# A change to a kernel

A Trainium2 kernel in raw Bass. Each change is traced through the code before it is run; then its result is given, and at the end why.

## The inputs

From the reference program:

~~~python
kernel_name = 'mk_seq_preln_d1_jaxref_r8_d3a063'
~~~

The reference program's inputs, by name, type and shape:

~~~text
L0_attn_hidden_states: float32 [16, 256, 128]
L0_attn_attn_norm_w: float32 [128]
L0_attn_Wq: float32 [128, 64]
L0_attn_Wk: float32 [128, 64]
L0_attn_Wv: float32 [128, 128]
L0_attn_Wg: float32 [128, 128]
L0_attn_Wgk1: float32 [128, 16]
L0_attn_Wgk2: float32 [16, 64]
L0_attn_bgk2: float32 [64]
L0_attn_gnorm_w: float32 [32]
L0_attn_Wo: float32 [128, 128]
L0_attn_mlp_norm_w: float32 [128]
L0_attn_W_gate: float32 [128, 352]
L0_attn_W_up: float32 [128, 352]
L0_attn_W_down: float32 [352, 128]
L0_ffn_ew: float32 [6, 3]
L0_ffn_act_w: float32 [6]
L0_ffn_We: float32 [20, 128, 128]
L0_ffn_be: float32 [20, 128]
L0_ffn_Wq: float32 [6, 128, 128]
L0_ffn_Wk: float32 [6, 128, 128]
L0_ffn_Wv: float32 [6, 128, 128]
L0_ffn_Wo: float32 [6, 128, 128]
L0_ffn_ln_g: float32 [128]
L0_ffn_ln_b: float32 [128]
~~~

## The kernel

This version passes the check below. Parts that the changes do not touch are left out, as marked.

~~~python
from contextlib import ExitStack
import numpy as np
import concourse.bass as bass
from concourse import mybir
ALU = mybir.AluOpType
ACT = mybir.ActivationFunctionType
AX_X = mybir.AxisListType.X
F32 = mybir.dt.float32
F32R = mybir.dt.float32r
BF16 = mybir.dt.bfloat16
U32 = mybir.dt.uint32
P = 128
D = 128
BATCH, T = 16, 256
TILES = BATCH * T // P
# ... lines 16 to 25 left out
ITERS = TILES // TPI
BPI = TOK // T
NODES, MAX_PREV, EDGES = 6, 5, 20
H, DH = 8, 16
PAIRS = H // 2
KT = T // P
LIVE = 8
GROUPS = BATCH // LIVE
STEPS = NODES * LIVE * GROUPS
VW = 32
GCOL = 4
JH = H // 2
HALF = P // 2
PARTS = 3
KROWS = PARTS * DH
MROW = 3
# ... lines 42 to 58 stand in the diff
    for c in range(NODES):
        n = min(c + 1, MAX_PREV)
        s = c - n
        out.append(dict(e=(at + n - 1, at, at + n // 2), src=(c - 1, s, s + n // 2)))
        at += n
    return out
GRAPH = graph()
LOGS = "natural_log_exp_and_others"
def mlp_bank(m, j):
    first = 4 if isinstance(j, int) and j == ITERS - 1 else 6
    return first + (0, 1, 0, 0, 1, 1, 0, 1)[m]
def fold_bank(c):
    return (3, 0, 3, 0, 3, 7)[c]
class Event:
    def __init__(self, sem, place, events):
        self.sem, self.place, self.events = sem, place, events
    def at(self, n):
        return n * self.events + self.place
# ... lines 77 to 90 left out
def build(nc, a, consts, out):
    ds = bass.ds
    with ExitStack() as ctx:
# ... lines 94 to 97 left out
        bank = [ctx.enter_context(nc.psum_tensor(f"bank{n}", [P, 512], F32)) for n in range(8)]
# ... lines 99 to 106 left out
        outT = cst[:, C_MASK:C_MASK + 2 * T]
# ... lines 108 to 110 left out
        xT = sb("xT", [P, TILES * P])
# ... lines 112 to 120 left out
        w_res = sb("w_res", [P, NODES, D])
        w_fold = sb("w_fold", [P, NODES, 3, D])
        w_out = sb("w_out", [P, NODES, D])
        bcol = sb("bcol", [P, NODES, 3])
        nb5 = sb("nb5", [P, D])
        lng = sb("lng", [P, 2, D])
        scal = sb("scal", [P, NODES * 4])
        beT = sb("beT", [P, EDGES])[:, :]
        bprod = sb("bprod", [P, NODES, 4])[:, :, :]
        nb5w = sb("nb5w", [P, D])[:, :]
        st = [sb(f"st{r}", [P, JH, 2 * T], F32R) for r in range(STACKS)]
        hl = [sb(f"hl{n}", [P, 4, T], F32R) for n in range(2)]
        qk = [sb(f"qk{n}", [P, 2, T])[:, :, :] for n in range(2)]
        mxp = [sb(f"mxp{n}", [P, KT, 2, MROW, JH], BF16) for n in range(2)]
        mrows = [sb(f"mrows{n}", [MCOLS, T], BF16) for n in range(2)]
# ... lines 136 to 142 stand in the diff
            def carve(*dims, rows=P):
                n = int(np.prod(dims))
                v = region[0:rows, at[0]:at[0] + n]
                at[0] += n
                assert at[0] <= UW, at[0]
                if len(dims) == 2:
                    v = v.rearrange("p (a b) -> p a b", a=dims[0])
                elif len(dims) == 3:
                    v = v.rearrange("p (a b c) -> p a b c", a=dims[0], b=dims[1])
                return v
            return carve, at
        carve, used = carver()
        xn = carve(TPI, D)
        xs = carve(TPI)
        hh = carve(TPI, D)
# ... lines 158 to 191 left out
        carve, used = carver()
# ... lines 193 to 197 left out
        wqkv_raw = xT[:, 0:3 * NODES * D].rearrange("p (j c n) -> p j c n", j=3, c=NODES)
        wo_raw = xT[:, 18 * D:24 * D].rearrange("p (c n) -> p c n", c=NODES)
        weT = xT[:, 24 * D:30 * D].rearrange("p (b n) -> p b n", b=2)
        be_rows = xT[0:EDGES, 30 * D:31 * D]
        used[0] = first_end
        we_raw = carve(EDGES, D)
        wqk = carve(2 * NODES, D).rearrange("p (j c) n -> p j c n", j=2)
        carve, used = carver()
        probT = [carve(KT * H, T) for _ in range(2)]
        rec = carve(KT * H)
        ctxc = carve(T)
        ctxT = carve(T)
        fy = [carve(KT, D) for _ in range(FYS)]
        fyn = carve(KT, D)
        fst = carve(KT, 6)
        fag = carve(KT, 2)
        fmean = carve(KT)
        fr = carve(KT)
        frt = carve(3, KT)
        lag = [carve(KT, 2) for _ in range(LATE, BATCH)]
        lroot = [carve(KT) for _ in range(LATE, BATCH)]
# ... lines 219 to 225 stand in the diff
        mrest = carve(KT * 2 * JH)
        x1n = carve(TPI, D)
        st2 = carve(TPI, 6)
        mv2 = carve(TPI, 2)
        ve3 = carve(TPI)
        rr3 = carve(TPI)
        rt3 = carve(TPI)
        def names(text):
            return {n: sem(n) for n in text.split()}
        def chain(name, events):
            one, events = sem(name), events.split()
            return {e: Event(one, k + 1, len(events)) for k, e in enumerate(events)}
        L = names("x_first x_half x_in const_in wa_in gk_in wo_in mlp_in cols_in nodew_in wout_in scal_in ln_in")
        S = names("wa_ok we_t we_c fold_ps fold_ok be_c "
                  "bias_w wz_ok am0 pads_ok eps_ok one_ok ones_ok heads_ok scaled_ok prep_d")
# ... lines 241 to 257 left out
        S.update(chain("bias", "bias_ps bias_c bo_ps bo_ok bias_f nb_b nb_ps"))
# ... lines 259 to 262 left out
        stacked = [sem(f"stacked{r}") for r in range(STACKS)]
# ... lines 264 to 279 left out
        class Step:
            def __init__(self, n):
                self.n = n
                self.c, self.lb = n % (NODES * LIVE) // LIVE, n % LIVE
                self.f = n // (NODES * LIVE) * LIVE + self.lb
                self.last = self.c == NODES - 1
            def nodes(self):
                whole, rest = divmod(self.n, NODES * LIVE)
                return whole * (NODES - 1) * LIVE + min(rest + 1, (NODES - 1) * LIVE)
# ... lines 289 to 294 left out
        def at_slot(t, behind):
            return Step(t - behind) if 0 <= t - behind < STEPS else None
        def node_slots(body):
            for t in range(EARLY, STEPS + W_AT):
                body(*stages(t))
        def stages(t):
            return (t, *(at_slot(t, n) for n in (0, S_AT, M_AT, X_AT, D_AT, Z_AT, W_AT, V_AT)))
        def place(t, kind, k):
            return t * len(ORDER) + ORDER.index((kind, k))
        def holder(p):
            for q in range(p - len(RING), EARLY * len(ORDER) - 1, -len(RING)):
                kind, k = ORDER[q % len(ORDER)]
                n = at_slot(q // len(ORDER), S_AT if kind == "s" else X_AT)
                if n is not None:
                    return kind, n.n * UNITS + 2 * k
            return None
        def s_bank(s, k, e):
            if s.n + S_AT < EARLY:
                return bank[FIRST_RING[(2 * k + e) % len(FIRST_RING)]]
            return bank[RING[place(s.n + S_AT, "s", k) % len(RING)][e]]
        def x_bank(x, k, e):
            return bank[RING[place(x.n + X_AT, "x", k) % len(RING)][e]]
# ... lines 317 to 321 left out
        def ends(bb, c):
            at = bb * T + (c + 1) * CHUNK - 1
            return eb[0:QK, at:at + 1]
        def decay(bb, c):
            at = bb * T + (c + 1) * CHUNK - 1
# ... lines 327 to 351 left out
        def _(sp):
# ... lines 353 to 373 left out
            def stack(a):
                r, old = a.n % STACKS, at_slot(a.n, STACKS)
                if old is not None:
                    sp.wait_ge(B["x_ps"], old.n * UNITS + UNITS)
                for blk, (k, q) in enumerate(((K_HI, Q_HI), (K_HI, Q_LO), (K_LO, Q_HI))):
                    if blk == 0:
                        sp.wait_ge(B["hi_ok"], a.n + 1)
                    if blk == 1:
                        sp.wait_ge(B["lo_ok"], a.n + 1)
                    for s in range(2):
                        to = HALF * s + DH * blk
                        sp.dma_start(st[r][to:to + DH, :, :].bitcast(F32),
                                     hl[a.n % 2][HALF * s:HALF * s + HALF, k:q + 1:q - k, :].bitcast(F32))\
                            .then_inc(stacked[r], 16)
            def maxima_rows(m):
                old = at_slot(m.n, 2)
                if old is not None:
                    sp.wait_ge(B["x_ps"], old.n * UNITS + UNITS)
                else:
                    sp.wait_ge(S["ones_ok"], 3)
                sp.wait_ge(B["mt_ok"], m.n + 1)
                sp.dma_start(mst[m.n % 2][0:(2 * MROW - 1) * MSTEP + 1:MSTEP, :, :], mrows[m.n % 2][:, :]).then_inc(m_in[m.n % 2], 16)
# ... lines 396 to 403 stand in the diff
            for f in range(LATE, BATCH):
                for t in range(KT):
                    sp.wait_ge(E[f - LATE]["done"], t + 1)
                    sp.dma_start(out_d[f][:, t:t + 1, :], xall[:, f * KT + t:f * KT + t + 1, :]).then_inc(B["last_stored"], 16)
            sp.wait_ge(B["last_stored"], 16 * KT * (BATCH - LATE))
        @block.gpsimd
        def _(pool):
            pool.memset(ones[:, :], 1.0).then_inc(S["ones_ok"], 1)
            for n in range(2):
                pool.memset(mst[n][:, :, :], 0.0).then_inc(S["ones_ok"], 1)
            pool.dma_start(scal[:, 0:18], a["L0_ffn_ew"].rearrange("a b -> (a b)").partition_broadcast(P)).then_inc(L["scal_in"], 16)
            pool.dma_start(scal[:, 18:24], a["L0_ffn_act_w"].partition_broadcast(P)).then_inc(L["scal_in"], 16)
            pool.dma_start(lng[:, 0, :], a["L0_ffn_ln_g"].partition_broadcast(P)).then_inc(L["ln_in"], 16)
            pool.dma_start(lng[:, 1, :], a["L0_ffn_ln_b"].partition_broadcast(P)).then_inc(L["ln_in"], 16)
            pool.memset(eps_col[:, :], RMS_EPS).then_inc(S["eps_ok"], 1)
# ... lines 419 to 425 left out
            def first(f, i, k, j):
# ... lines 427 to 435 left out
                if f is None and i is None and k is not None:
                    split(stages(0)[1])
# ... lines 438 to 442 left out
                    pool.tensor_tensor(tiles, x2, tiles, ALU.add).then_inc(A["res_ok"], 1)
# ... lines 444 to 452 left out
            def split(a):
                to = hl[a.n % 2]
                old = at_slot(a.n, 2)
                if old is not None:
                    pool.wait_ge(stacked[old.n % STACKS], 96 * old.uses(STACKS))
                pool.wait_ge(B["qk_ok"], a.n + 1)
                pool.tensor_tensor(to[:, K_HI::Q_HI - K_HI, :], qk[a.n % 2], one_col[:, :].unsqueeze(2).to_broadcast([P, 2, T]), ALU.mult)\
# ... lines 460 to 467 left out
            def split_maxima(m):
                old = at_slot(m.n, 2)
                if old is not None:
                    pool.wait_ge(B["mt_ps"], old.n + 1)
# ... lines 472 to 483 left out
            def stack_heads():
                pool.wait_ge(L["nodew_in"], 16 * 6)
                for j in range(2):
                    for c in range(NODES):
# ... lines 488 to 492 left out
                for c in range(NODES):
# ... lines 494 to 496 left out
            def value_ones():
                pool.wait_ge(S["fold_ok"], NODES)
# ... lines 499 to 505 left out
            def phase(t, a, s, m, x, d, z, w, v):
                if m is not None:
                    split_maxima(m)
                if w is not None and w.last and w.f < LATE:
                    final_root(pool, w)
                if v is not None and v.last and v.f < LATE:
                    pool.wait_ge(B["off_ok"], v.f + 1)
                    final_scale(pool, v)
                if z is not None and z.c == 3:
                    last_offset(z)
                if a is not None:
                    split(a)
                if v is not None and v.last and v.f < LATE:
                    pool.wait_ge(B["out_ok"], v.f + 1)
                    pool.dma_start(out_d[v.f], xall[:, v.f * KT:v.f * KT + KT, :]).then_inc(B["out_stored"], 16)
            pool.wait_ge(L["ln_in"], 32)
            for t in range(1, EARLY):
                phase(*stages(t))
            node_slots(phase)
            pool.wait_ge(B["out_stored"], 16 * LATE)
        @block.scalar
        def _(act):
# ... lines 528 to 537 left out
            def first(f, i, k, j):
# ... lines 539 to 545 left out
                if draining:
                    gate_tanh(j, 0)
                    if k is not None:
                        phase(*stages(0))
                    gate_tanh(j, 1)
                    if k is None:
                        phase(*stages(2))
# ... lines 553 to 575 left out
                if i is not None:
                    act.wait_ge(A["g_ps"], i + 1)
                    act.activation(sg, bank[0][:, :], ACT.Tanh, scale=0.5).then_inc(A["eg_ok"], 1)
                if j is not None:
                    gate_tanh(j, 2)
                if k is not None:
                    act.wait_ge(A["nT_ps"], k + 1)
                    if j is not None:
                        act.wait_ge(A["up_ps"], j * MT + MT)
                    act.activation(nT, bank[5][:, :], ACT.Copy).then_inc(A["nT_ok"], 1)
                if f is not None:
                    act.wait_ge(A["hT_ps"], f + 1)
                    act.activation(hT, bank[2][:, :], ACT.Copy).then_inc(A["hT_ok"], 1)
                if f is None and i is None and k is not None:
                    phase(*stages(1))
                    return
# ... lines 592 to 597 stand in the diff
                    act.activation(za, za, ACT.Exp).then_inc(A["e_ok"].sem, 1)
                    act.wait_ge(A["e_ok"].sem, A["e_ok"].at(f))
                    act.activation(za, za, ACT.Ln, bias=1.0).then_inc(A["l_ok"].sem, 1)
                if i is not None:
                    act.wait_ge(A["o_ps"].sem, A["o_ps"].at(i))
                    act.activation(sq, bank[0][:, :], ACT.Square).then_inc(A["sq_ok"].sem, 1)
                    act.activation(osb, bank[0][:, :], ACT.Copy).then_inc(A["o_ok"].sem, 1)
                if j is not None:
                    inverse_root(ve3, rr3, j, "ve3_ok", "r3l", "r3a")
                if i is not None:
                    if isinstance(i, int) and i == 0:
                        act.wait_ge(S["we_t"], 1)
                        act.activation(beT, bank[6][:, 3 * D:3 * D + EDGES], ACT.Copy).then_inc(S["be_c"], 1)
                        transposed_weights(0)
                        transposed_weights(1)
                    act.wait_ge(S["eps_ok"], 1)
                    act.wait_ge(A["ms_ps"].sem, A["ms_ps"].at(i))
                    act.activation(sq, bank[5][:, :], ACT.Ln, bias=eps_col[:, 0:1]).then_inc(A["msl_ok"].sem, 1)
# ... lines 616 to 622 left out
            def inverse_root(v, r, n, ready, log, done, sems=A, scale=1.0, bias=0.0):
                act.wait_ge(sems[ready].sem, sems[ready].at(n))
                act.activation(r, v, ACT.Ln, scale=scale, bias=bias).then_inc(sems[log].sem, 1)
                act.wait_ge(sems[log].sem, sems[log].at(n))
                act.activation(r, r, ACT.Exp, scale=-0.5).then_inc(sems[done].sem, 1)
            def copy_qk(a):
                act.wait_ge(B["qk_ps"], a.n + 1)
                old = at_slot(a.n, 2)
                if old is not None:
                    act.wait_ge(B["lo_ok"], old.n + 1)
                act.activation(qk[a.n % 2][:, 0, :], bank[IN][:, 0:T], ACT.Identity, bias=bcol[:, a.c, 1:2])
                act.activation(qk[a.n % 2][:, 1, :], bank[IN][:, T:2 * T], ACT.Identity, bias=bcol[:, a.c, 0:1]).then_inc(B["qk_ok"], 1)
            def copy_xT(j, of):
                act.wait_ge(A["xT_ps"], j + 1)
                act.activation(xT[:, ds(j * TOK, TOK)], bank[of][:, :], ACT.Copy).then_inc(A["xT_ok"], 1)
# ... lines 638 to 643 left out
                act.wait_ge(S["we_t"], c + 1)
                if c >= 2:
                    act.wait_ge(S["fold_ps"], c - 1)
                act.activation(weT[:, c % 2, :], bank[6 + c % 2][:, 0:3 * D], ACT.Copy).then_inc(S["we_c"], 1)
            def later_weights():
                for c in range(2, NODES):
                    transposed_weights(c)
            def exps(x, k):
                g, kt = unit(k)
                for e in range(2):
                    u = x.n * UNITS + 2 * k + e
                    act.wait_ge(B["x_ps"], u + 1)
                    if x.n > 1 and k == 0 and e == 0:
                        act.wait_ge(B["pv_ok"], x.n - 1)
                    to = probT[x.n % 2][:, kt * H:kt * H + H, :].rearrange("p (j s) q -> p j s q", s=2)[:, 2 * g:2 * g + 2, e, :]
# ... lines 659 to 665 stand in the diff
                if m.n < VALS:
                    act.wait_ge(B["vones"], m.n + 1)
                v = vaug[m.n % VALS].rearrange("p k (h w) -> p k h w", w=VW)
                act.activation(v[:, :, :, 0:DH], bank[IN][:, 0:T].rearrange("p (k h d) -> p k h d", k=KT, h=H), ACT.Copy).then_inc(B["vals_ok"], 1)
            def copy_rows(m):
                act.wait_ge(B["mt_ps"], m.n + 1)
                old = at_slot(m.n, 2)
                if old is not None:
                    act.wait_ge(m_in[old.n % 2], 16 * old.uses(2))
                act.activation(mrows[m.n % 2][:, :], bank[IN][0:MCOLS, 0:P].bitcast(BF16), ACT.Copy).then_inc(B["mt_ok"], 1)
            def late_root(k):
                act.wait_ge(B["fag_ok"].sem, B["fag_ok"].at(LATE + k))
                act.activation(lroot[k], lag[k][:, :, 1], ACT.Ln, bias=eps_col[:, 0:1]).then_inc(E[k]["log"], 1)
                act.wait_ge(E[k]["log"], 1)
                act.activation(lroot[k], lroot[k], ACT.Exp, scale=-0.5).then_inc(E[k]["exp"], 1)
            def final_rows(z):
# ... lines 682 to 684 left out
                for t in range(KT):
                    n = act.activation(fyn[:, t, :], fy[z.f % FYS][:, t, :], ACT.Identity, scale=fr[:, t:t + 1], bias=fmean[:, t:t + 1])
                n.then_inc(B["fyn_ok"].sem, 1)
            def phase(t, a, s, m, x, d, z, w, v):
                if x is not None:
                    exps(x, 0)
                if w is not None and w.last and w.f < LATE:
                    if w.f > 0:
                        act.wait_ge(B["fyn_ok"].sem, B["fyn_ok"].at(w.f - 1))
                    inverse_root(fag[:, :, 1], fr, w.f, "fag_ok", "frl", "fra", B, bias=eps_col[:, 0:1])
                if z is not None and z.last and z.f >= LATE:
                    late_root(z.f - LATE)
                if t - 6 in TAILS:
                    copy_xT(TAILS[t - 6], IN)
                if m is not None:
                    copy_rows(m)
                if x is not None:
                    exps(x, 1)
                if t - 3 in TAILS:
                    inverse_root(ve3, rr3, TAILS[t - 3], "ve3_ok", "r3l", "r3a")
                if x is not None:
                    exps(x, 2)
                if a is not None:
                    copy_qk(a)
                if x is not None:
                    exps(x, 3)
                if d is not None and not d.last:
                    copy_node(d)
                if m is not None:
                    copy_vals(m)
                if w is not None and w.last and w.f < LATE:
                    final_rows(w)
            slots(act, first, {0: later_weights})
            act.preload_act_table_set(LOGS)
            node_slots(phase)
        @block.vector
        def _(dve):
            def scale_q(c):
                return scal[:, 3 * c:3 * c + 1]
            def first(f, i, k, j):
# ... lines 725 to 752 left out
                    scale_fold(4)
                    scale_fold(5)
                    biases()
                if e is not None:
                    newton(dve, ve3, rr3, rt3, e, "r3a", "r3b", "r3c", "rstd3_ok")
                if f is not None:
                    moments(bst, mv, f, "mv1")
                    dve.wait_ge(A["mv1"].sem, A["mv1"].at(f))
                    dve.tensor_scalar(ve[:, 0, :], mv[:, :, 1], LN_EPS, None, ALU.add)
                    dve.tensor_scalar(ve[:, 1, :], mv[:, :, 1], 1.0 + RMS_EPS, RMS_EPS * LN_EPS, ALU.mult, ALU.add).then_inc(A["ve_ok"].sem, 1)
                if e is not None:
                    dve.wait_ge(A["rstd3_ok"].sem, A["rstd3_ok"].at(e))
                    x1_rows(e, range(TPI))
                draining = f is None and i is None
                if draining:
# ... lines 768 to 778 stand in the diff
                    newton(dve, ve2, rr2, rt2, k, "r2a", "r2b", "r2c", "rstd2_ok")
                if i is not None:
                    scores(i, 0)
                    scores(i, 1)
                if j is not None and not draining:
                    silu_gate(j, 0)
                    silu_gate(j, 1)
                if f is not None:
                    newton(dve, ve, rr, rt, f, "ra", "rb", "rc", "rstd1_ok")
                    dve.wait_ge(A["rstd1_ok"].sem, A["rstd1_ok"].at(f))
                    if i is not None:
                        dve.wait_ge(A["xn_ok"], i + 1)
                    dve.tensor_tensor(xs, rr[:, 0, :], ve[:, 1, :], ALU.mult).then_inc(A["xa_ok"], 1)
                    dve.wait_ge(A["xa_ok"], f + 1)
                    dve.tensor_tensor(xs, xs, rr[:, 1, :], ALU.mult)
                    for t in range(TPI):
# ... lines 795 to 800 left out
                    dve.wait_ge(L["wo_in"], 16)
                    dve.tensor_scalar(wo[:, :], wo[:, :], cols[:, 2:3], 0.5, ALU.mult, ALU.mult)
                if j is not None and not draining:
                    times_up(j, 0)
                    times_up(j, 1)
                if i is not None:
                    dve.wait_ge(S["pads_ok"], 3)
                    dve.wait_ge(A["kv_ps"], i + 1)
                    for c in range(3):
                        dve.scalar_tensor_tensor(kvs[0:QK, 0, c, :], update(0, c), ends(0, c), state_mask, ALU.mult, ALU.mult)
                if j is not None:
                    silu_gate(j, 2)
                if i is not None:
                    for c in range(3):
                        n = dve.scalar_tensor_tensor(kvs[0:QK, 1, c, :], update(1, c), ends(1, c), state_mask, ALU.mult, ALU.mult)
                    n.then_inc(A["kvs_ok"].sem, 1)
# ... lines 817 to 824 stand in the diff
                if i is not None:
                    scores(i, 2)
                    scores(i, 3)
                if j is not None:
                    add_mlp(j)
                    if f is None and i is None:
                        return
                    x1_stats(j)
                    dve.wait_ge(A["bn2"].sem, A["bn2"].at(j))
                if f is not None:
                    dve.wait_ge(A["z_ps"], f + 1)
                    zps = bank[1][:, 0:TPI * QK].rearrange("p (t k) -> p t k", t=TPI)
                    dve.tensor_tensor(zb, zps, bgk[:, :].unsqueeze(1).to_broadcast([P, TPI, QK]), ALU.add).then_inc(A["zb_ok"].sem, 1)
                    dve.wait_ge(A["zb_ok"].sem, A["zb_ok"].at(f))
                    dve.scalar_tensor_tensor(za, zb, -1.0, zb, ALU.mult, ALU.min).then_inc(A["za_ok"].sem, 1)
                if j is not None:
# ... lines 841 to 861 left out
                dve.tensor_tensor(tiles, quads(mlp_bank(6, j)), tiles, ALU.add).then_inc(A["x1_ok"], 1)
# ... lines 863 to 893 left out
            def scores(i, t):
                dve.wait_ge(S["am0"], 1)
                dve.wait_ge(a_ps[t], i + 1)
                dve.copy_predicated(am[:, t, :], causal, bank[[4, 1][t % 2]][:, :]).then_inc(A["am_ok"], 1)
# ... lines 898 to 911 left out
            def scale_weights():
# ... lines 913 to 920 left out
                bp = bank[5][:, 0:3 * NODES].rearrange("p (c j) -> p c j", j=3)
                dve.tensor_tensor(bprod[:, :, 0:3], bp, ew, ALU.mult).then_inc(S["bias_c"].sem, 1)
            def biases():
                dve.wait_ge(S["bias_c"].sem, S["bias_c"].at(0))
                dve.tensor_scalar(bcol[:, :, 0:1], bprod[:, :, 0:1], float(DH) ** -0.5, None, ALU.mult)
                dve.tensor_copy(bcol[:, :, 1:2], bprod[:, :, 1:2])
                dve.wait_ge(S["be_c"], 1)
                for c in range(NODES):
# ... lines 929 to 932 left out
                dve.tensor_tensor(bcol[:, :, 2:3], bank[6][:, 64:64 + NODES].unsqueeze(2), scal[:, 18:24].unsqueeze(2), ALU.mult)\
# ... lines 934 to 936 left out
                dve.tensor_tensor(bcol[:, :, 2:3], bcol[:, :, 2:3], bprod[:, :, 3:4], ALU.add).then_inc(S["bias_f"].sem, 1)
                dve.wait_ge(S["bias_f"].sem, S["bias_f"].at(0))
                dve.tensor_copy(nb5w, bcol[:, NODES - 1, 2:3].to_broadcast([P, D])).then_inc(S["nb_b"].sem, 1)
# ... lines 940 to 942 left out
            def maxes(s, k, halves=(0, 1)):
                qt, g = unit(k)
                for e in halves:
                    dve.wait_ge(B["s_ps"], s.n * UNITS + 2 * k + e + 1)
                    old = at_slot(s.n, 2)
                    if old is not None and k == 0 and e == 0:
                        dve.wait_ge(B["mlo_ok"], old.n + 1)
                    to = (qt * 2 + e) * JH + 2 * g
                    dve.tensor_reduce(mx[s.n % 2][:, to:to + 2], s_bank(s, k, e)[:, :].rearrange("p (j k) -> p j k", j=2), AX_X, ALU.max,
                                      negate=True).then_inc(B["max_ok"], 1)
            def normalise(d):
                blocks = outT.rearrange("p (g b w) -> p g b w", g=2, w=VW)
                dve.wait_ge(B["pv_ok"], d.n + 1)
                dve.transpose(outT, bank[OUT][:, :]).then_inc(B["outT_ok"].sem, 1)
# ... lines 957 to 959 left out
                dve.tensor_tensor(ctxc.rearrange("p (b g d) -> p g b d", g=2, d=DH), blocks[:, :, :, 0:DH],
                                  rec.rearrange("p (g b) -> p g b", g=2).unsqueeze(3).to_broadcast([P, 2, T // VW, DH]), ALU.mult)\
# ... lines 962 to 967 left out
            def final_sum(z):
# ... lines 969 to 971 left out
                dve.tensor_tensor(fy[z.f % FYS], bank[OUT][:, T:2 * T].rearrange("p (t d) -> p t d", t=KT),
# ... lines 973 to 1024 left out
            def phase(t, a, s, m, x, d, z, w, v):
                if z is not None and z.last:
                    final_sum(z)
                if z is not None and z.last and z.f >= LATE:
                    late_stats(z.f - LATE)
                if s is not None:
                    maxes(s, 0)
                if s is not None:
                    maxes(s, 1)
                if d is not None:
                    normalise(d)
                if s is not None:
                    maxes(s, 2, (0,))
                if d is not None:
                    transpose_back(d)
                if z is not None and z.last and z.f < LATE:
                    final_stats(z)
                if s is not None:
                    maxes(s, 2, (1,))
                    maxes(s, 3)
                if z is not None and z.last and z.f >= LATE:
                    if z.f > LATE:
                        late_scale(z.f - 1 - LATE)
                    late_rows(z.f - LATE)
                    if z.n == STEPS - 1:
                        late_scale(z.f - LATE)
                if t in TAILS:
                    x1_stats(TAILS[t], (0, 1))
                if t - 1 in TAILS:
                    x1_stats(TAILS[t - 1], (2, 3))
                if t - 2 in TAILS:
                    dve.wait_ge(A["bn2"].sem, A["bn2"].at(TAILS[t - 2]))
                    x1_moments(TAILS[t - 2])
                if t - 3 in TAILS:
                    x1_norm(TAILS[t - 3], (0, 1))
                if t - 4 in TAILS:
                    x1_rows(TAILS[t - 4], (2, 3))
            slots(dve, first, {0: scale_weights, 2: last_bias})
            node_slots(phase)
        @block.tensor
        def _(pe):
# ... lines 1066 to 1078 left out
            def first(f, i, k, j):
# ... lines 1080 to 1084 left out
                if k is not None:
# ... lines 1086 to 1091 left out
                    if f is None and i is None:
                        project_qk(stages(0)[1])
# ... lines 1094 to 1108 left out
                if isinstance(i, int) and i == 1:
                    fold_products(4)
                    fold_products(5)
                    for c in range(NODES):
# ... lines 1113 to 1115 left out
                if i is not None:
# ... lines 1117 to 1122 left out
                    for t in range(TPI):
                        n = mm(bank[3][:, t * D:(t + 1) * D], keT[:, t, :], vsb[:, t, :])
                    n.then_inc(A["kv_ps"], 1)
                    if isinstance(i, int) and i == 0:
                        warm(4)
                    if isinstance(i, int) and i == 1:
                        pe.wait_ge(S["fold_ok"], NODES)
                        warm(4)
                if e is not None:
                    transpose_x1(e, 2)
                if k is not None and f is not None or i is not None and k is not None:
                    transpose_n(k)
                if i is not None:
                    for t in range(2, TPI):
                        pe.wait_ge(A["am_ok"], TPI * i + t - 1)
                        heads_scores(i, t)
# ... lines 1139 to 1151 stand in the diff
                    up(j, 2)
                if k is not None and f is None and i is None:
                    transpose_n(k)
                    project_qk(stages(1)[1])
                if f is not None:
                    pe.wait_ge(A["h_ok"], f + 1)
                    if e is not None:
                        pe.wait_ge(A["xT_ok"], e + 1)
                    for t in range(TPI):
                        n = pe.transpose(bank[2][:, t * P:(t + 1) * P], hh[:, t, :], ident)
# ... lines 1162 to 1171 stand in the diff
                    if isinstance(f, int) and f in (0, 1, 2):
                        warm(3)
                    pe.wait_ge(A["hT_ok"], f + 1)
                    if i is None:
                        pe.wait_ge(S["wz_ok"], 1)
                    else:
                        pe.wait_ge(A["am_ok"], TPI * i + TPI)
                    for t in range(TPI):
                        n = mm(bank[1][:, t * QK:(t + 1) * QK], hT[:, t * P:(t + 1) * P], wz[:, :])
                    n.then_inc(A["z_ps"], 1)
                if i is not None:
                    pe.wait_ge(A["sg_ok"], i + 1)
                    for t in range(TPI):
                        pe.wait_ge(A["am_ok"], TPI * i + t + 1)
                        for h in range(GH):
# ... lines 1187 to 1227 left out
                pe.wait_ge(A["n_ok"], k + 1)
                for t in range(TPI):
                    n = pe.transpose(bank[5][:, t * P:(t + 1) * P], nn[:, t, :], ident)
                n.then_inc(A["nT_ps"], 1)
            def mlp_out(j):
                pe.wait_ge(A["si_ok"], j * MT + MT)
                for m in range(MT):
                    if m == MT - 1:
                        pe.wait_ge(A["hid_ok"], j * MT + MT)
                    for t in range(TPI):
                        n = mm(bank[mlp_bank(6, j)][:, t * P:(t + 1) * P], hid[0:MROWS[m], m, t * P:(t + 1) * P], wd[0:MROWS[m], m, :],
                               start=(m == 0 and t == 0), stop=(m == MT - 1), skip=True)
                n.then_inc(A["y_ps"], 1)
            def transpose_x1(j, to):
                pe.wait_ge(A["xn2_ok"], j + 1)
                for t in range(TPI):
# ... lines 1244 to 1250 stand in the diff
                    pe.wait_ge(B["node_ok"], Step(a.n - LIVE).nodes())
                m = at_slot(a.n, M_AT)
                if a.c == 0:
                    pe.wait_ge(A["xT_ok"], a.f * T // TOK + 1)
                if a.n > 0:
                    pe.wait_ge(B["qk_ok"], a.n)
                if m is not None:
                    pe.wait_ge(B["mt_ok"], m.n + 1)
                    if m.n > 0:
                        pe.wait_ge(B["vals_ok"], m.n)
                mm(bank[IN][:, 0:T], w_fold[:, a.c, 1, :], source(a, g[1]))
                mm(bank[IN][:, T:2 * T], w_fold[:, a.c, 0, :], source(a, g[0])).then_inc(B["qk_ps"], 1)
            def project_v(m, a):
                if a is not None:
                    pe.wait_ge(B["qk_ok"], a.n + 1)
# ... lines 1266 to 1293 left out
            def fold_weights():
                pe.wait_ge(S["be_c"], 1)
                pe.wait_ge(A["msl_ok"].sem, A["msl_ok"].at(0))
                for b, nodes in enumerate(((0, 1), (2,), (3, 4), (5,))):
                    fold_products(b)
                    fold_transposes(b + 2)
                    for c in nodes:
                        for j in range(3):
                            e = GRAPH[c]["e"][j]
                            k = mm(bank[5][:, 3 * c + j:3 * c + j + 1], stacked_heads(j, c), beT[:, e:e + 1])
                k.then_inc(S["bias_ps"].sem, 1)
            def folded():
                pe.wait_ge(S["bo_ok"].sem, S["bo_ok"].at(0))
            def last_bias():
                pe.wait_ge(S["nb_b"].sem, S["nb_b"].at(0))
                mm(bank[6][:, 256:256 + D], nb5w, ident).then_inc(S["nb_ps"].sem, 1)
                pe.wait_ge(S["prep_d"], 1)
            def banks_free(t, kind, k, e):
                old = holder(place(t, kind, k))
                if old is None and t == EARLY:
                    pe.wait_ge(B["max_ok"], UNITS)
                elif old is None:
                    pe.wait_ge(A["x1_ok"], ITERS)
                elif old[0] == "s":
                    pe.wait_ge(B["max_ok"], old[1] + e + 1)
                else:
                    pe.wait_ge(B["exp_ok"], old[1] + e + 1)
            def scores(s, k):
                qt, g = unit(k)
                r = s.n % STACKS
                if k == 0:
                    pe.wait_ge(stacked[r], 96 * s.uses(STACKS))
                if s.n + S_AT < EARLY:
                    if 2 * k + 1 >= len(FIRST_RING):
                        pe.wait_ge(B["max_ok"], 2 * k + 2 - len(FIRST_RING))
                else:
                    for e in range(2):
                        banks_free(s.n + S_AT, "s", k, e)
                for n in range(2):
                    for e in range(2):
                        rows, j = slice(HALF * e, HALF * e + KROWS), 2 * g + n
                        i = mm(s_bank(s, k, e)[:, n * T:n * T + T], st[r][rows, j, T + qt * P:T + qt * P + P], st[r][rows, j, 0:T])
                        if n == 1:
                            i.then_inc(B["s_ps"], 1)
            def weights(x, k):
                g, kt = unit(k)
                r = x.n % STACKS
                if k == 0:
                    pe.wait_ge(m_in[x.n % 2], 16 * x.uses(2))
                for e in range(2):
                    rows = slice(HALF * e, HALF * e + HALF)
                    banks_free(x.n + X_AT, "x", k, e)
                    mm(x_bank(x, k, e)[:, :].rearrange("p (j q) -> p j q", j=2), ones[rows, :], mst[x.n % 2][rows, 2 * g:2 * g + 2, :], stop=False, skip=True)
                for n in range(2):
                    for e in range(2):
                        rows, j = slice(HALF * e, HALF * e + KROWS), 2 * g + n
                        i = mm(x_bank(x, k, e)[:, n * T:n * T + T], st[r][rows, j, kt * P:kt * P + P], st[r][rows, j, T:2 * T],
# ... lines 1351 to 1353 left out
            def transpose_maxima(m):
# ... lines 1355 to 1357 left out
                else:
                    pe.wait_ge(B["qk_ok"], M_AT)
# ... lines 1360 to 1363 left out
            def pv(d):
                pe.wait_ge(B["exp_ok"], d.n * UNITS + UNITS)
                pe.wait_ge(B["vals_ok"], d.n + 1)
                if d.n > 0:
                    old = Step(d.n - 1)
                    if old.last:
                        pe.wait_ge(B["fin_read"].sem, B["fin_read"].at(old.f))
                    else:
                        pe.wait_ge(B["node_ok"], old.nodes())
                for g in range(2):
                    for kt in range(KT):
                        for j in range(GCOL):
                            h = g * GCOL + j
                            k = mm(bank[OUT][32 * j:32 * j + 32, g * T:(g + 1) * T], vaug[d.n % VALS][:, kt, VW * h:VW * h + VW],
                                   probT[d.n % 2][:, kt * H + h, :], start=(kt == 0), stop=(kt == KT - 1), skip=True)
                k.then_inc(B["pv_ok"], 1)
            def residual(d):
                to, prev = bank[OUT], source(d, GRAPH[d.c]["src"][0])
                pe.wait_ge(B["outT_ok"].sem, B["outT_ok"].at(d.n))
                if not d.last:
                    mm(to[:, T:2 * T], w_res[:, d.c, :], prev, stop=False)
                else:
                    for t in range(KT):
                        mm(to[:, T + t * P:T + (t + 1) * P], prev[:, t * P:(t + 1) * P], w_res[:, d.c, :], start=(t == 0), stop=False, skip=True)
            def project(d):
                to = bank[OUT]
                pe.wait_ge(B["ctxT_ok"].sem, B["ctxT_ok"].at(d.n))
                if not d.last:
                    mm(to[:, T:2 * T], w_out[:, d.c, :], ctxT, start=False).then_inc(B["node_ps"].sem, 1)
                else:
                    for t in range(KT):
                        k = mm(to[:, T + t * P:T + (t + 1) * P], ctxT[:, t * P:(t + 1) * P], w_out[:, d.c, :], start=False, skip=True)
                    k.then_inc(B["node_ps"].sem, 1)
            def phase(t, a, s, m, x, d, z, w, v):
                def burst(xs, ss):
                    if x is not None:
                        for k in xs:
                            weights(x, k)
                    if s is not None:
                        for k in ss:
                            scores(s, k)
                burst((0,), (0, 1))
                if t - 6 in TAILS:
                    pe.wait_ge(B["vals_ok"], m.n)
                    transpose_x1(TAILS[t - 6], IN)
                if d is not None:
                    pv(d)
                if t - 6 in TAILS:
                    pe.wait_ge(A["xT_ok"], TAILS[t - 6] + 1)
                if m is not None:
                    transpose_maxima(m)
                burst((1, 2), (2,))
                if t in (EARLY, EARLY + 1):
                    warm(2, OUT)
                if a is not None:
                    project_qk(a)
                if d is not None:
                    residual(d)
                burst((3,), (3,))
                if t in (EARLY, EARLY + 1):
                    warm(2, OUT)
                if d is not None:
                    project(d)
                if m is not None:
                    project_v(m, a)
            slots(pe, first, {0: fold_weights, 1: folded, 2: last_bias})
            pe.wait_ge(S["ones_ok"], 4)
            node_slots(phase)
# ... lines 1432 to 1435 left out
def kernel(**inputs):
# ... lines 1437 to 1440 left out
    for name in _INS:
        v = np.ascontiguousarray(inputs[name])
        arrays[f"in_{name}"] = v
        aps[name] = nc.dram_tensor(f"in_{name}", v.shape, mybir.dt.from_np(v.dtype), kind="ExternalInput").ap()
    arrays["in_constants"] = constants()
    consts = nc.dram_tensor("in_constants", (P, C_END), F32, kind="ExternalInput").ap()
    out = nc.dram_tensor("out_0", (BATCH, T, D), F32, kind="ExternalOutput").ap()
# ... lines 1448 to 1450 left out
~~~

## The check

Each version is built for the chip and then run in the instruction-level simulator with its race detector on. The run must end, and the outputs must be finite and agree with the reference within bounds. A version can fail by a data race, a semaphore race, a deadlock, NaN or inf, wrong values, a read of memory that it has not written, or a refusal by the build. The simulator fills memory that was never written with NaN and refuses most reads of bytes that still belong to an earlier tile.

## Change 1, to the kernel above

~~~diff
--- before.py
+++ after.py
@@ -42,17 +42,18 @@
 MCOLS = 2 * MROW * JH
 MSTEP = 24
 UNITS = 8
-S_AT, M_AT, X_AT, D_AT, Z_AT, W_AT, V_AT = 2, 3, 4, 5, 6, 7, 8
+S_AT, M_AT, X_AT, D_AT, Z_AT, W_AT, V_AT = 3, 4, 5, 6, 7, 8, 9
 FYS = 3
 LATE = BATCH - 2
-STACKS = 5
+STACKS = 6
 VALS = 3
 FIRST_RING = (0, 1, 2)
 RING = ((4, 5), (0, 1), (2, 6))
 ORDER = (("x", 0), ("s", 0), ("s", 1), ("x", 1), ("x", 2), ("s", 2), ("x", 3), ("s", 3))
 IN, OUT = 3, 7
-EARLY = 3
+EARLY = 4
 TAILS = {8: ITERS - 2, 12: ITERS - 1}
+NODE_AT = (0, 1, 2, 3, 1)
 K_HI, Q_LO, K_LO, Q_HI = range(4)
 def graph():
     out, at = [], 0
@@ -136,7 +137,7 @@
         mst = [sb(f"mst{n}", [P, JH, T], BF16) for n in range(2)]
         ones = sb("ones", [P, P], BF16)
         identb = sb("identb", [P, P], BF16)
-        UW = 22760
+        UW = 20128
         region = sb("region", [P, UW])
         def carver():
             at = [0]
@@ -219,7 +220,7 @@
         lmean = [carve(KT) for _ in range(LATE, BATCH)]
         lhalf = [carve(KT) for _ in range(LATE, BATCH)]
         lrt = [carve(KT) for _ in range(LATE, BATCH)]
-        node = carve(LIVE, NODES - 1, T)
+        node = carve(LIVE, NODES - 2, T)
         used[0] = max(used[0], first_end)
         vaug = [carve(KT, H * VW) for _ in range(VALS)]
         mx = [carve(KT * 2 * JH) for _ in range(2)]
@@ -396,8 +397,8 @@
             def phase(t, a, s, m, x, d, z, w, v):
                 if m is not None:
                     maxima_rows(m)
-                if a is not None:
-                    stack(a)
+                if at_slot(t, 1) is not None:
+                    stack(at_slot(t, 1))
             for t in range(EARLY):
                 phase(*stages(t))
             node_slots(phase)
@@ -592,6 +593,7 @@
                 if i is not None or j is not None:
                     act.preload_act_table_set(LOGS)
                 if f is None and i is None:
+                    phase(*stages(3))
                     return
                 if f is not None:
                     act.wait_ge(A["za_ok"].sem, A["za_ok"].at(f))
@@ -659,7 +661,7 @@
                     act.activation(to, x_bank(x, k, e)[:, :].rearrange("p (j q) -> p j q", j=2), ACT.Exp).then_inc(B["exp_ok"], 1)
             def copy_node(z):
                 act.wait_ge(B["node_ps"].sem, B["node_ps"].at(z.n))
-                act.activation(node[:, z.lb, z.c, :], bank[OUT][:, T:2 * T], ACT.Identity, bias=bcol[:, z.c, 2:3])\
+                act.activation(node[:, z.lb, NODE_AT[z.c], :], bank[OUT][:, T:2 * T], ACT.Identity, bias=bcol[:, z.c, 2:3])\
                     .then_inc(B["node_ok"], 1)
             def copy_vals(m):
                 act.wait_ge(B["v_ps2"], m.n + 1)
@@ -768,11 +770,11 @@
                     silu_gate(j, 0)
                     silu_gate(j, 1)
                     if k is None:
-                        maxes(stages(2)[2], 0)
+                        maxes(stages(3)[2], 0)
                     times_up(j, 0)
                     times_up(j, 1)
                     if k is None:
-                        maxes(stages(2)[2], 1)
+                        maxes(stages(3)[2], 1)
                 if k is not None:
                     dve.wait_ge(A["ss_ok"].sem, A["ss_ok"].at(k))
                     dve.tensor_scalar(ve2, ss, 1.0 / D, RMS_EPS, ALU.mult, ALU.add).then_inc(A["ve2_ok"].sem, 1)
@@ -817,8 +819,8 @@
                 if j is not None:
                     times_up(j, 2)
                     if f is None and i is None and k is None:
-                        maxes(stages(2)[2], 2)
-                        maxes(stages(2)[2], 3)
+                        maxes(stages(3)[2], 2)
+                        maxes(stages(3)[2], 3)
                 if i is not None:
                     dve.wait_ge(A["eg_ok"], i + 1)
                     dve.scalar_tensor_tensor(sg, sg, 1.0, bank[0][:, :], ALU.add, ALU.mult).then_inc(A["sg_ok"], 1)
@@ -1139,13 +1141,13 @@
                 if j is not None:
                     last = f is None and i is None and k is None
                     if last:
-                        scores(stages(2)[2], 0)
+                        scores(stages(3)[2], 0)
                         project_qk(stages(2)[1])
                     for m in range(2):
                         pe.wait_ge(A["si_ok"], j * MT + m + 1)
                         up(j, m)
                     if last:
-                        scores(stages(2)[2], 1)
+                        scores(stages(3)[2], 1)
                     pe.wait_ge(A["hid_ok"], j * MT + 1)
                     gate(j, 2)
                     pe.wait_ge(A["hid_ok"], j * MT + 2)
@@ -1162,10 +1164,11 @@
                     n.then_inc(A["hT_ps"], 1)
                 if j is not None:
                     if last:
-                        scores(stages(2)[2], 2)
+                        scores(stages(3)[2], 2)
+                        project_qk(stages(3)[1])
                     mlp_out(j)
                     if last:
-                        scores(stages(2)[2], 3)
+                        scores(stages(3)[2], 3)
                     if f is None and i is None:
                         return
                 if f is not None:
@@ -1244,7 +1247,7 @@
                     n = pe.transpose(bank[to][:, t * P:(t + 1) * P], x1n[:, t, :], ident)
                 n.then_inc(A["xT_ps"], 1)
             def source(s, n):
-                return xT[:, s.f * T:s.f * T + T] if n < 0 else node[:, s.lb, n, :]
+                return xT[:, s.f * T:s.f * T + T] if n < 0 else node[:, s.lb, NODE_AT[n], :]
             def project_qk(a):
                 g = GRAPH[a.c]["src"]
                 if a.c > 0:
~~~

### Trace

1. The hunks, in order.
 - Constants: the stage offsets go to 3..9, `STACKS` to 6 and `EARLY` to 4, and `NODE_AT = (0, 1, 2, 3, 1)` is new.
 - `UW` falls from 22760 to 20128.
 - `node` gets 4 slots per lane.
 - SP: `stack` runs for `at_slot(t, 1)`.
 - ACT: `phase(*stages(3))` is added at the drain's end; `copy_node` writes through `NODE_AT`.
 - DVE: the drain maxes use `stages(3)[2]`.
 - PE: the drain scores use `stages(3)[2]`, and a `project_qk(stages(3)[1])` is added; `source` reads through `NODE_AT`.

2. Does node 4 overwrite node 1 while node 1 is still needed? `graph()` gives these src tuples: c=0 (-1,-1,-1), c=1 (0,-1,0), c=2 (1,-1,0), c=3 (2,-1,1), c=4 (3,-1,1), c=5 (4,0,2). Node 1 is last read as a source at c=4. Index 0 feeds q and the residual and index 1 feeds k in the printed lines; index 2 is left for v. For step n with c=4, v is projected at slot n+4. `copy_node` runs at slot n+6 after `node_ps`, which PE raises later in its own queue; the Trainium skill's TensorE page states that matmuls start and complete in program order. Node 5 reads slots 1, 0 and 2, holding nodes 4, 0 and 2. The sharing closes.

3. Does a node arrive in time? `project_qk(a)` waits `node_ok` at `Step(a.n - LIVE).nodes()`. Step n-8 is copied at slot n-2, and the read is at slot n. Step 8 (c=1) needs step 0, copied at slot 6: earlier than slot 8. Closed.

4. Space in `region`, in fp32 words. probT 8192, rec 16, ctxc and ctxT 512, fy 768, fyn 256 make 9744. fst, fag, fmean, fr and frt add 26, giving 9770. lag 8 and the four small late pairs 16 give 9794. node is 8·4·256 = 8192, giving 17986. vaug 1536 gives 19522, mx 32 gives 19554, mrest 16 gives 19570, x1n 512 gives 20082, st2 24, mv2 8 and ve3, rr3, rt3 12 give 20126. The limit is 20128, so it fits by 2 words. `first_end` comes from left-out lines and could raise this; nothing printed shows that. A new `st` buffer adds 4·512 = 2048 words per partition while `region` loses 2632, so the SBUF total falls.

5. SP moves `stack` one slot later. Step n is stacked at SP slot n+1 and scored at slot n+3. Buffer n%6 was last read by x of step n-6 at slot n-1, with `x_ps` waited on. Pool's `split(n)` waits for the stack of n-2, issued at SP slot n-1 after `maxima_rows(n-5)`, whose `mt_ok` belongs to the same slot n-1. No cycle appears. The early SP loop t=0..3 stacks steps 0, 1 and 2, and slot 4 stacks step 3.

6. The new drain `project_qk` of step 3. It waits `xT_ok` ≥ 3·256//512+1 = 2 and `qk_ok` ≥ 3. ACT gives the third `qk_ok` in `phase(*stages(2))`, after `gate_tanh(j, 1)` and before `gate_tanh(j, 2)`. m is None because 3-4 < 0. ACT's `copy_qk(3)` needs `qk_ps` 4 and `lo_ok` 2. Pool reaches split of step 1 without needing later stages. Bank 3 is free after `qk_ok` 3. No deadlock here.

7. Loop ends. `node_slots` covers t=4..103. z=95 is met at t=102, and v=93 (f=13, the last below `LATE`) at t=102. Closed. At t=14, `transpose_x1` waits `vals_ok` ≥ 10, which means steps 0..9, and step 9 was projected at slot 13. Closed.

8. `EARLY` also enters the bank ring. `place(t, kind, k)` is 8t plus the position in `ORDER`. Before, at t=3, s0 was place 25 (25%3=1, banks 0,1), s1 26 (banks 2,6), s2 29 (banks 2,6), s3 31 (banks 0,1). So the first slot stayed off banks 4 and 5. Now at t=4, s0 is place 33 (33%3=0, `RING[0]` = banks 4,5), s1 34 (banks 0,1), s2 37 (banks 0,1), s3 39 (banks 4,5). Who still uses banks 4 and 5 at that time?

9. The last MLP iteration, j=7, has `mlp_bank(6, 7)` = 4+0 = 4. PE's `mlp_out(j)` writes bank 4, and DVE's `add_mlp` reads it: `dve.tensor_tensor(tiles, quads(mlp_bank(6, j)), tiles, ALU.add).then_inc(A["x1_ok"], 1)`.

10. What does `scores(step 1, 0)` wait for at t=4? `banks_free(4, "s", 0, e)` calls `holder(33)`, whose loop is `range(30, 31, -3)`: empty, so None. With `t == EARLY` the branch taken is `pe.wait_ge(B["max_ok"], UNITS)`, i.e. 8. The branch that waits `A["x1_ok"]` for `ITERS` is skipped. In the earlier version banks 4,5 were first taken at t=4 (place 33, not `EARLY`), through the `x1_ok` branch.

11. Does `max_ok` = 8 imply that `add_mlp(7)` is done? DVE order in the last drain call is `times_up(j, 2)`, `maxes(stages(3)[2], 2)`, `maxes(stages(3)[2], 3)`, and then `add_mlp(j)`. The eighth `max_ok` can therefore fire before the bank 4 read is done.

12. Is there another order? After the drain's `scores(..., 3)`, PE returns, waits `ones_ok` 4, and enters t=4. x and d are None (4-5 and 4-6 are negative), so the burst goes straight to `scores(step 1, 0)`. Its other wait is `stacked[1]` ≥ 96, which rests on step 1's q/k copies and splits; these come from slots 1 and 2, upstream of this `add_mlp`. The visible `ones_ok` increments are Pool memsets; the fourth is left out. None of the printed waits depends on `x1_ok` 8.

13. So the matmul into `s_bank(step 1, 0, 0)` = bank 4 (columns 0..511, all partitions) can run while DVE reads the same bank for the last residual sum. The Trainium skill's PSUM page calls a TensorE write against a VectorE read on one bank and quadrant a `PSUM_COLLISION`, with no arbitration. The matmul may also overwrite the MLP result before it is added, so wrong values could follow.

14. Weighing: the node sharing, the space and the new drain projection close. The unordered bank 4 access does not depend on any left-out value, except an unlikely fourth `ones_ok` tied to `add_mlp`. Both instructions are released by the same `max_ok` event, so they are unordered on every schedule, and a race detector should meet this ahead of any comparison of outputs. The forecast is a data race on PSUM bank 4 at slot 4.

Verdict before the run: it fails with a data race (chance of passing: 5 in 100).

### Result

The version failed with a data race.

~~~text
PsumBankConflict: PSUM bank conflict (core 0): PE WRITE(bank4) and the earlier DVE READ(bank4) both use PSUM bank 4, partitions 0-31, and nothing orders them: the earlier instruction is DVE instruction #525 and engine PE is only synchronized with DVE instructions through #524.
Prior Instruction I-7041 : DVE TensorTensor wait:S[res_ok]>=8 out=[dt.float32@xall_set+3584:[[4096, 128], [1, 512]]] in=[dt.float32@bank4_set:[[512, 128], [1, 512]], dt.float32@xall_set+3584:[[4096, 128], [1, 512]]] op=AluOpType.add  update:S[x1_ok]++1
Current Instruction I-10592 :  PE Matmult wait:S[max_ok]>=8 out=[dt.float32@bank4_set:[[512, 128], [1, 256]]] in=[dt.float32r@st1_set:[[2048, 48], [1, 256]], dt.float32r@st1_set+256:[[2048, 48], [1, 128]]] start_tensor_calc=True stop_tensor_calc=True tile_size=(64, 128) tile_position=(0, 0) 
~~~

## Trying a fix

Steps 8 to 11 found it: the PE write of `bank4` waits `max_ok` 8, while `add_mlp` (DVE #525) reads it afterwards. Slot 4 must avoid banks 4 and 5; rotating `RING` restores the earlier sequence, without making the first scores wait `x1_ok`.

~~~diff
--- before.py
+++ after.py
@@ -49,5 +49,5 @@
 VALS = 3
 FIRST_RING = (0, 1, 2)
-RING = ((4, 5), (0, 1), (2, 6))
+RING = ((0, 1), (2, 6), (4, 5))
 ORDER = (("x", 0), ("s", 0), ("s", 1), ("x", 1), ("x", 2), ("s", 2), ("x", 3), ("s", 3))
 IN, OUT = 3, 7
~~~

At slot 4, places 33 and 39 now take banks 0 and 1, and 34 and 37 take 2 and 6, as slot 3 did before. Banks 4 and 5 first appear at place 41, slot 5, where `holder` gives None and `x1_ok` 8 is awaited. No count or space changes. The risk is another fault later in the node sharing or six-buffer schedule; the counts there close on the printed lines. Chance of passing: 87 in 100.

The patched version passed the check.

The run confirms that the order closes under the race detector, and that the node sharing and six stack buffers pass with it; it was not run on a chip. The patch cures the fault: slot 4 again uses the banks of the original's slot 3, and the ring's first use of banks 4 and 5 waits for the last residual sum. It gives up nothing of the change and leaves every wait as it was. That nothing else still uses banks 0, 1, 2 and 6 at slot 4 rests in part on left-out lines; the passing run met no conflict there.

## Why change 1 failed

The rule comes from the Trainium skill's PSUM page: a TensorE write and a VectorE read of one bank and quadrant need an order.

Before the change, places 25, 26, 29 and 31 kept the first ring slot off banks 4 and 5, and place 33 took the `x1_ok` branch.

A chip would be exposed too: the hardware does not arbitrate, and colliding reads mostly return wrong data (not run).

The trace in hindsight. Steps 8 to 11 decided it, and they hold.

Step 14 is false in "Both instructions are released by the same `max_ok` event": only the matmul waits `max_ok` ≥ 8; the printed add waits `res_ok` ≥ 8 and merely follows the maxes in DVE order. The conclusion stands without it.

Step 4 rested on the left-out `first_end`; the build accepted the carving and the patched version passed. Step 12 rested on the left-out fourth `ones_ok`; the failing run settles that it does not order the pair. Wrong values, named in step 13, could follow from the same race, which the patched version lacks; the failing run stopped at the race and shows none. The columns 0..511 in step 13 are those of the unit's two matmuls into the bank together; the reported one writes columns 0..255.

To carry over. When a pipeline-depth constant also enters a modulo bank index and selects a first-use wait, recompute which bank each first place gets, and check that the wait taken covers the earlier uses of that bank by other engines.
